# A change to a kernel

A Trainium2 kernel in raw Bass. Each change is traced through the code before it is run; then its result is given, and at the end why.

## The inputs

From the reference program:

~~~python
kernel_name = 'mk_recurrent_d1_jaxref_r8_870a1b'
~~~

The reference program's inputs, by name, type and shape:

~~~text
L0_attn_x: float32 [16, 256, 128]
L0_attn_w_q: float32 [128, 128]
L0_attn_w_k: float32 [8, 128]
L0_attn_w_v: float32 [8, 128]
L0_attn_w_out: float32 [128, 128]
L0_attn_softmax_scale: float32 [1]
L0_ffn_norm_scale: float32 [128]
L0_ffn_gate_w: float32 [128, 8]
L0_ffn_gate_b: float32 [8]
L0_ffn_mlp1_w: float32 [8, 128, 512]
L0_ffn_mlp1_b: float32 [8, 512]
L0_ffn_mlp2_w: float32 [8, 256, 128]
L0_ffn_mlp2_b: float32 [8, 128]
~~~

## The kernel

This version passes the check below. Parts that the changes do not touch are left out, as marked.

~~~python
from contextlib import ExitStack
import numpy as np
import concourse.bass as bass
from concourse import mybir
from concourse.alu_op_type import AluOpType as ALU
ACT = mybir.ActivationFunctionType
F32 = mybir.dt.float32
BF16 = mybir.dt.bfloat16
I32 = mybir.dt.int32
AX = mybir.AxisListType.X
P = 128
B, S, D = 16, 256, 128
HEADS = 16
DK = D // HEADS
TOKENS = B * S
TILES = TOKENS // P
GROUPS = TILES // 4
E, INNER, TOPK = 8, 256, 2
LIMIT, ALPHA, EPS = 7.0, 1.702, 1e-5
UNITS = 2 * B
HU = HEADS // 2
UCOLS = HU * S
CH = 8
KROWS = 9 * DK
MROW = 96
SORTED = TOPK * TOKENS // P + E
PAIRS = SORTED // 2
ROW = D + 4
BIG = 3.0e38
def replicated(ap, times, at):
    dims = [list(d) for d in ap.ap]
    return bass.AP(ap.tensor, ap.offset, dims[:at] + [[0, times]] + dims[at:])
def await_ge(eng, semaphore, value, passed):
    eng.wait_ge(semaphore, value)
    if not isinstance(value, int):
        eng.sem_inc(passed, 1)
def build(nc, x, wq, w24, wout, nscale, gate_b, w1, b1, w2, b2, scale, out):
    ctx = ExitStack()
    with ctx:
        def sb(name, shape, dt=F32):
            return ctx.enter_context(nc.sbuf_tensor(name, shape, dt))
        def sem(name):
            return ctx.enter_context(nc.semaphore(name))
        q_dram = nc.dram_tensor("q_dram", [B, 3, P, S], BF16, kind="Internal").ap()
        bias_dram = nc.dram_tensor("bias_dram", [3, E * 2 * INNER + E * D], BF16, kind="Internal").ap()
        sorted_dram = nc.dram_tensor("sorted_dram", [SORTED * P, ROW], F32, kind="Internal").ap()
        y_dram = nc.dram_tensor("y_dram", [TOPK * TOKENS + SORTED * P, D], F32, kind="Internal").ap()
        x_all = sb("x_all", [P, TILES, D])
        xn_all = sb("xn_all", [P, TILES, D])
        s_all = sb("s_all", [P, TILES, D])
# ... lines 51 to 54 left out
        wout_sb = sb("wout_sb", [P, D])
# ... lines 56 to 63 left out
        ident = sb("ident", [P, P])
        ident_b = sb("ident_b", [P, P], BF16)
        before = sb("before", [P, P], BF16)
        ones_b = sb("ones_b", [P, P], BF16)
# ... lines 68 to 87 left out
        k_exp = sb("k_exp", [P, 2, S], BF16)
        v_use = sb("v_use", [P, 2, 2, 32])
        probs = sb("probs", [P, 2, CH, 512])
# ... lines 91 to 93 left out
        m_T = sb("m_T", [3 * HU, 2, S], BF16)
        o_T = sb("o_T", [P, 2, 512])
        inv_sum = sb("inv_sum", [P, 2, 4, 4])
        o_n = sb("o_n", [P, 2, D])
        o_nT = sb("o_nT", [P, S])
        rs = sb("rs", [P, 10, TILES])
        oh_b = sb("oh_b", [P, TILES * E], BF16)
# ... lines 101 to 108 left out
        rt = s_all[:, 8:TILES, :].rearrange("p (i t) d -> p i (t d)", t=2)
# ... lines 110 to 131 left out
        yb = q_all[:, :].rearrange("p (a t c) -> p a t c", a=4, t=4)
        fb = qs[:, :, :].rearrange("p i c -> p (i c)").bitcast(F32).rearrange("p (a t d) -> p a t d", a=8, t=4)
        ps = ctx.enter_context(nc.psum_tensor("ps", [P, 8, 512], F32))
        ex_bank = [ps[:, 0, :], ps[:, 1, :]]
        mx_bank = [ps[:, 2, :], ps[:, 3, :], ps[:, 6, :]]
        MX_ORDER = ((0, 1, 2, 0, 1, 2, 0, 1), (2, 0, 1, 2, 0, 1, 2, 1))
        pv_bank = [ps[:, 4, :], ps[:, 5, :]]
        misc = ps[:, 7, :]
        names = """x_in0 x_in1 x_in2 x_in3 wp_in w_in w2_in w1_in w24_ok pad_in ident_ok krow_in const_in stat var_ok std_ok ms_ok rms_ok xn_ok xT_ps xT_sb q_ps q_sb kv_ps kv_sb
            krow_ok kst_ps kst_sb v_ok bias_ok bias_w bias_r dve ones_in
            qpart q_w0 q_w1 qs_in0 qs_in1 qs_in2 qs_in3 km_in0 km_in1 ke_in0 ke_in1 v_in0 v_in1
# ... lines 143 to 154 left out
        y_out = [m[f"y_out{i}"] for i in range(4)]
        x_in = [m[f"x_in{i}"] for i in range(4)]
        N_WP, N_W = 4, 5
        QT = TILES // 4
        def f_of(g):
            return fb[:, g % 4, :, :]
        def attention(eng, step):
            for u in range(-2, 4):
                step(u, u)
            with eng.Fori(1, UNITS // 4 - 1) as it:
                for r in range(4):
                    step(4 * it + r, 4 + r)
            for u in range(UNITS - 4, UNITS):
                step(u, u)
        def last_and_first(attend, expert):
            for i in range(3):
                attend(UNITS + i, UNITS + i)
                expert(i - 1, i - 1)
        def experts(eng, step):
            for q in range(2, 8):
                step(q, q)
            with eng.Fori(2, PAIRS // 4 - 1) as it:
                for r in range(4):
                    step(4 * it + r, 8 + r)
            for q in range(PAIRS - 4, PAIRS + 2):
                step(q, q)
        block = ctx.enter_context(nc.Block())
        @block.sync
        def _(sp):
# ... lines 184 to 186 left out
            def load_q(u, n, g, gn):
                await_ge(sp, q_w[gn % 2], 32 * (g // 2) + 32, m["sp_passed"])
                if n >= 4:
                    await_ge(sp, m["exp_ps"], CH * (u - 3), m["sp_passed"])
                src = q_dram[bass.ds(2 * g + (n % 4) // 2, 1)].rearrange("a i (d h) s -> (a i d) (h s)", d=DK)
                src = src[:, (n % 2) * UCOLS:(n % 2 + 1) * UCOLS]
                sp.dma_start(qs[0:KROWS, n % 4, :], replicated(src, 3, 0)).then_inc(qs_in[n % 4], 16)
            def load_k(dst, b, s):
                sp.dma_start(dst, k_stack[:, bass.ds(b * S, S)]).then_inc(s, 16)
            def load_v(b, n):
                sp.dma_start(v_use[:, n % 2, :, :], v_all[:, bass.ds(2 * b, 2), :]).then_inc(v_in[n % 2], 16)
            await_ge(sp, m["ones_in"], 1, m["sp_passed"])
            for u in range(3):
# ... lines 200 to 220 left out
            def turn(u, n):
                if n >= 0:
                    loads(u, n)
                if -1 <= n <= UNITS - 2:
                    await_ge(sp, m["mT_sb"], u + 2, m["sp_passed"])
                    sp.dma_start(qs[MROW:MROW + 3, (n + 1) % 4, :], m_T[:, (n + 1) % 2, :]
                                 ).then_inc(m_in[(n + 1) % 2], 16)
            def loads(u, n):
                if n + 3 < UNITS:
                    load_q(u + 3, n + 3, (u - n % 4) // 4 + (n % 4 + 3) // 4, n // 4 + (n % 4 + 3) // 4)
                if n % 2 == 0 and n // 2 + 2 < B:
                    await_ge(sp, m["max_ps"], CH * (u + 2), m["sp_passed"])
                    if n < 4:
                        sp.wait_ge(m["kst_sb"], 4)
                    load_k(k_max[:, (n // 2) % 2, :], (u - n % 2) // 2 + 2, km_in[(n // 2) % 2])
                if n % 2 == 0 and n // 2 + 1 < B:
                    if n >= 2:
                        await_ge(sp, m["exp_ps"], CH * u, m["sp_passed"])
                    load_k(k_exp[:, (n // 2 + 1) % 2, :], (u - n % 2) // 2 + 1, ke_in[(n // 2 + 1) % 2])
                if n % 2 == 1 and n // 2 + 1 < B:
# ... lines 241 to 266 left out
            def load_sorted(q, n):
                if n >= 4:
                    await_ge(sp, m["xsT_ps"], q - 3, m["sp_passed"])
                    await_ge(sp, m["p_ok"], q - 3, m["sp_passed"])
                    await_ge(sp, m["dest_ok"], 3 * (q - 3), m["sp_passed"])
                sp.dma_start(xs[:, n % 4, :, :],
                             sorted_dram[bass.ds(q * 2 * P, 2 * P), :].rearrange("(t p) c -> p t c", p=P)
                             ).then_inc(xs_in[n % 4], 16)
# ... lines 275 to 292 left out
        def _(pool):
            gp = nc.gpsimd
            count = [0]
            def link(ins):
                count[0] += 1
                ins.then_inc(m["prow"], 1)
                await_ge(pool, m["prow"], count[0], m["pool_passed"])
# ... lines 300 to 345 left out
            PER = 6
# ... lines 347 to 396 left out
            def send(q, n):
                r = n % 4
                await_ge(pool, m["y_ok"], 2 * q + 2, m["pool_passed"])
                for t in range(2):
                    gp.indirect_dma_start(out=y_dram, out_offset=bass.IndirectOffsetOnAxis(ap=dest_i[:, r, t:t + 1], axis=0),
                                          in_=ys[:, r, t, :], in_offset=None).then_inc(y_out[r], 16)
# ... lines 403 to 418 left out
        def _(act):
# ... lines 420 to 434 left out
            for dst, src in others:
                act.dma_start(dst, src).then_inc(m["w_in"], 16)
            def deviation(h):
                act.wait_ge(m["var_ok"], h + 1)
                sc.activation(lnb[:, 3, QT * h:QT * h + QT], lnb[:, 2, QT * h:QT * h + QT], ACT.Sqrt
                              ).then_inc(m["std_ok"], 1)
            def evac_xT(g):
                act.wait_ge(m["xT_ps"], g + 1)
                if g >= 2:
                    act.wait_ge(m["kv_ps"], g - 1)
                sc.activation(xnT[:, g % 2, :], ps[:, g % 2, :], ACT.Copy).then_inc(m["xT_sb"], 1)
            def evac_q(g):
                act.wait_ge(m["q_ps"], g + 1)
                sc.activation(q_all[:, g * 512:(g + 1) * 512], ps[:, 2 + g % 2, :], ACT.Identity,
                              scale=sc_col[:, 0:1]).then_inc(m["q_sb"], 1)
            def evac_kv(g):
                act.wait_ge(m["kv_ps"], g + 1)
                sc.activation(kvg[:, 4 * g:4 * g + 4, :], ps[:, 4 + g % 2, 0:96].rearrange("p (t c) -> p t c", t=4),
                              ACT.Copy).then_inc(m["kv_sb"], 1)
            def evac_kst(i):
                act.wait_ge(m["kst_ps"], i + 1)
                sc.activation(k_stack[:, i * 1024:(i + 1) * 1024], ps[:, 6 + i % 2, :].bitcast(BF16),
                              ACT.Copy).then_inc(m["kst_sb"], 1)
            deviation(0)
            deviation(1)
            act.wait_ge(m["wp_in"], 16 * N_WP)
            for g in range(GROUPS + 1):
                if g < GROUPS:
                    evac_xT(g)
                if g >= 1:
                    evac_q(g - 1)
                    evac_kv(g - 1)
                if g in (1, 3):
                    deviation((g + 3) // 2)
                if g == 6:
                    evac_kst(0)
                    evac_kst(1)
            evac_kst(2)
            evac_kst(3)
            act.wait_ge(m["ms_ok"], 1)
            sc.activation(lnb[:, 5, :], lnb[:, 4, :], ACT.Sqrt).then_inc(m["rms_ok"], 1)
            act.wait_ge(m["e_ok"], 1)
            sc.activation(rs[:, 5, :], rs[:, 4, :], ACT.Exp).then_inc(m["e_exp"], 1)
            def step(u, n):
                if 0 <= n < UNITS:
                    between(u, n)
                    for k in range(CH):
                        act.wait_ge(m["exp_ps"], CH * u + k + 1)
                        if k == 0 and n >= 2:
                            act.wait_ge(m["pv_ok"], u - 1)
                        sc.activation(probs[:, n % 2, k, :], ex_bank[k % 2], ACT.Exp).then_inc(m["exp_ok"], 1)
                        if k == 2:
                            evac_s(u, n)
                        if k == 4 and n <= UNITS - 2:
                            evac_m(u, n)
                        if k == 7:
                            evac_on(u, n)
                else:
                    evac_s(u, n)
                    between(u, n)
                    if -1 <= n <= UNITS - 2:
                        evac_m(u, n)
                    evac_on(u, n)
            def between(u, n):
                if 0 <= n - 2 < UNITS:
                    act.wait_ge(m["pv_ok"], u - 1)
                    if n - 2 >= 2:
                        act.wait_ge(m["oT_ps"], u - 3)
                    sc.activation(o_T[:, n % 2, :], pv_bank[n % 2], ACT.Copy).then_inc(m["oT_sb"], 1)
            def evac_m(u, n):
                act.wait_ge(m["mT_ps"], u + 2)
                if n + 1 >= 2:
                    act.wait_ge(m_in[(n + 1) % 2], 16 * ((u + 1 - (n + 1) % 2) // 2))
                sc.activation(m_T[:, (n + 1) % 2, :], misc.bitcast(BF16)[0:3 * HU, 0:S], ACT.Copy
                              ).then_inc(m["mT_sb"], 1)
            def evac_on(u, n):
                if n % 2 == 1 and 0 <= n - 3 < UNITS:
                    act.wait_ge(m["onT_ps"], (u - 1) // 2)
                    sc.activation(o_nT[:, :], misc[:, 0:S], ACT.Copy).then_inc(m["onT_sb"], 1)
            def evac_s(u, n):
                if n % 2 == 0 and 0 <= n - 4 < UNITS:
                    act.wait_ge(m["s_ps"], (u - 2) // 2)
                    if n == 4:
                        act.wait_ge(m["route_ok"], 1)
                    sc.activation(s_all[:, bass.ds(u - 4, 2), :], misc[:, 0:2 * D].rearrange("p (t d) -> p t d", t=2),
                                  ACT.Copy, scale=0.5).then_inc(m["s_ok"], 1)
            attention(act, step)
            def expert(q, n):
                if 0 <= n - 2 < PAIRS:
                    act.wait_ge(m["hT_ps"], q - 1)
                    if n - 2 >= 1:
                        act.wait_ge(m["y_ps"], q - 2)
                    sc.activation(hT, ps[:, 5, :], ACT.Copy, scale=0.5).then_inc(m["hT_sb"], 1)
                if 0 <= n + 1 < PAIRS:
                    act.wait_ge(m["xsT_ps"], q + 2)
                    if n == -1:
                        act.wait_ge(m["pv_ok"], UNITS - 1)
                    if n + 1 >= 2:
                        act.wait_ge(m["h_ps"], q)
                    sc.activation(xT[:, (n + 1) % 2, :], ps[:, 6, 0:256], ACT.Copy).then_inc(m["xsT_sb"], 1)
                if 0 <= n < PAIRS:
                    act.wait_ge(m["g_ok"], q + 1)
                    if n >= 2:
                        act.wait_ge(m["gt_ok"], q - 1)
                    sc.activation(th[:, n % 2, :], glu[:, n % 2, :], ACT.Tanh, scale=ALPHA / 2).then_inc(m["th_ok"], 1)
                if 0 <= n - 2 < PAIRS:
                    act.wait_ge(m["y_ps"], q - 1)
                    act.wait_ge(m["p_ok"], q - 1)
                    if n - 2 >= 4:
                        act.wait_ge(y_out[(n - 2) % 4], 32 * ((q - 2 - (n - 2) % 4) // 4))
                    for t in range(2):
                        sc.activation(ys[:, (n - 2) % 4, t, :], ps[:, 4, t * D:(t + 1) * D], ACT.Identity,
                                      scale=p_st[:, (n - 2) % 4, t:t + 1]).then_inc(m["y_ok"], 1)
            last_and_first(step, expert)
            experts(act, expert)
            for g in range(GROUPS):
                act.wait_ge(m["f_ok"], g + 1)
                sc.activation(fb[:, 4 + g % 4, :, :], f_of(g), ACT.Tanh, scale=0.5).then_inc(m["fth_ok"], 1)
        @block.tensor
        def _(pe):
# ... lines 555 to 558 left out
            def turn_keys(i):
                pe.wait_ge(m["krow_ok"], i // 2 + 1)
                if i >= 2:
                    pe.wait_ge(m["kst_sb"], i - 1)
                for t in range(8):
                    last = te.transpose(ps[:, 6 + i % 2, :].bitcast(BF16)[:, t * P:(t + 1) * P],
                                        k_rows[:, 8 * i + t, :], ident_b[:, :])
                last.then_inc(m["kst_ps"], 1)
            for g in range(GROUPS + 1):
# ... lines 568 to 574 left out
                if g >= 1:
                    r = (g - 1) % 2
                    pe.wait_ge(m["xT_sb"], g)
                    if g >= 3:
                        pe.wait_ge(m["q_sb"], g - 2)
                        pe.wait_ge(m["kv_sb"], g - 2)
                    te.matmul(ps[:, 2 + r, :], wq_sb[:, :], xnT[:, r, :], start=True, stop=True).then_inc(m["q_ps"], 1)
                    for t in range(4):
                        last = te.matmul(ps[:, 4 + r, t * 24:(t + 1) * 24], xnT[:, r, t * P:(t + 1) * P],
# ... lines 584 to 593 left out
            pe.wait_ge(m["kst_sb"], 4)
            pe.wait_ge(m["q_sb"], GROUPS)
            pe.wait_ge(m["xT_sb"], GROUPS)
            def scores_exp(u, n, k):
                tt, j = k // 4, k % 4
                if k == 0:
                    pe.wait_ge(m_in[n % 2], 16 * ((u - n % 2) // 2) + 16)
                    pe.wait_ge(ke_in[(n // 2) % 2], 16 * ((u - n % 4) // 4) + 16)
                if n > 0 or k >= 2:
                    pe.wait_ge(m["exp_ok"], CH * u + k - 1)
                te.matmul(ex_bank[k % 2], k_exp[:, (n // 2) % 2, tt * P:(tt + 1) * P],
                          qs[:, n % 4, j * 512:(j + 1) * 512], start=True, stop=True).then_inc(m["exp_ps"], 1)
            def scores_max(u, n, k):
                st, j = k // 4, k % 4
                if k == 0:
                    pe.wait_ge(qs_in[n % 4], 16 * ((u - n % 4) // 4) + 16)
                    pe.wait_ge(km_in[(n // 2) % 2], 16 * ((u - n % 4) // 4) + 16)
                bank = MX_ORDER[n % 2][k]
                before_it = (MX_ORDER[1 - n % 2] + MX_ORDER[n % 2][:k])[::-1].index(bank)
                if n > 0 or k > before_it:
                    pe.wait_ge(m["max_ok"], CH * u + k - before_it)
                for e in range(2):
                    at = (2 * j + e) * S + st * P
                    last = te.matmul(mx_bank[bank][:, e * S:(e + 1) * S], qs[0:MROW, n % 4, at:at + P],
                                     k_max[0:MROW, (n // 2) % 2, :], start=True, stop=True)
                last.then_inc(m["max_ps"], 1)
            def values(v, n, tt):
                if tt == 0:
                    pe.wait_ge(m["exp_ok"], CH * v + CH)
                    pe.wait_ge(v_in[(n // 2) % 2], 16 * ((v - n % 4) // 4) + 16)
                    if n >= 2:
                        pe.wait_ge(m["on_ok"], 2 * (v - 1))
                    if n == 1:
                        pe.wait_ge(m["rank_sb"], 1)
                for j in range(4):
                    last = te.matmul(pv_bank[n % 2][32 * j:32 * j + 32, :], v_use[:, (n // 2) % 2, tt, :],
                                     probs[:, n % 2, 4 * tt + j, :], start=(tt == 0), stop=(tt == 1))
                if tt == 1:
                    last.then_inc(m["pv_ok"], 1)
            def turn_m(u, n):
                if not -1 <= n <= UNITS - 2:
                    return
                pe.wait_ge(m["mpart"], 5 * (u + 2))
                if n % 2 == 0 and n >= 4:
                    pe.wait_ge(m["s_ok"], (u - 2) // 2)
                elif n >= 0:
                    pe.wait_ge(m["mT_sb"], u + 1)
                for st in range(2):
                    last = te.transpose(misc.bitcast(BF16)[0:3 * HU, st * P:(st + 1) * P],
                                        m_parts[:, (n + 1) % 2, st, :, :].rearrange("p i h -> p (i h)"), ident_b[:, :])
                last.then_inc(m["mT_ps"], 1)
            def ranks():
                pe.wait_ge(m["oh_ok"], 1)
                te.matmul(pv_bank[1][:, 0:256], before[:, :], oh_b[:, :], start=True, stop=True)
                te.matmul(pv_bank[1][:, 256:512], ones_b[:, :], oh_b[:, :], start=True, stop=True
                          ).then_inc(m["rank_ps"], 1)
            def turn_o(u, n):
                if 0 <= n - 2 < UNITS:
                    pe.wait_ge(m["oT_sb"], u - 1)
                    for i in range(4):
                        last = te.transpose(pv_bank[n % 2][:, i * P:(i + 1) * P], o_T[:, n % 2, i * P:(i + 1) * P], ident[:, :])
                    last.then_inc(m["oT_ps"], 1)
            def turn_on(u, n):
                if n % 2 == 1 and 0 <= n - 3 < UNITS:
                    pe.wait_ge(m["on_ok"], 2 * (u - 1))
                    pe.wait_ge(m["mT_sb"], (u + 2) if n <= UNITS - 2 else UNITS)
                    for st in range(2):
                        last = te.transpose(misc[:, st * P:(st + 1) * P], o_n[:, st, :], ident[:, :])
                    last.then_inc(m["onT_ps"], 1)
            def project(u, n):
                if n % 2 == 0 and 0 <= n - 4 < UNITS:
                    pe.wait_ge(m["onT_sb"], (u - 2) // 2)
                    for st in range(2):
                        last = te.matmul(misc[:, st * D:(st + 1) * D], o_nT[:, st * P:(st + 1) * P], wout_sb[:, :],
                                         start=True, stop=True)
                    last.then_inc(m["s_ps"], 1)
            def step(u, n):
                for k in range(CH):
                    if 0 <= n < UNITS:
                        scores_exp(u, n, k)
                    if n + 2 < UNITS:
                        scores_max(u + 2, n + 2, k)
                    if k == 0:
                        project(u, n)
                    if k == 2:
                        turn_o(u, n)
                        if n == 1:
                            ranks()
                    if k == 4:
                        turn_m(u, n)
                    if k == 3:
                        if 0 <= n - 1 < UNITS:
                            values(u - 1, n - 1, 0)
                    if k == 6:
                        turn_on(u, n)
                    if k == 7 and 0 <= n - 1 < UNITS:
                        values(u - 1, n - 1, 1)
            attention(pe, step)
            packed = [None, None]
            def expert(q, n):
                if n == -1:
                    pe.wait_ge(m["max_ok"], CH * UNITS)
                if n == 0:
                    pe.wait_ge(m["exp_ok"], CH * UNITS)
                    pe.wait_ge(m["bias_r"], 16)
                    pe.wait_ge(m["w1_in"], 64)
                    pe.wait_ge(m["w2_in"], 16)
                if n == 2:
                    pe.wait_ge(m["on_ok"], 2 * UNITS)
                if n >= 0 and n % 4 == 0:
                    for h in range(2):
                        if h == 1 or n < PAIRS:
                            packed[h] = pe.value_load(eid_i[0:1, h, bass.ds((q - n % 4) // 4, 1)],
                                                      min_val=0, max_val=8 ** 8 - 1)
                if 0 <= n - 2 < PAIRS:
                    r = n % 2
                    pe.wait_ge(m["hid_ok"], q - 1)
                    if n - 2 >= 1:
                        pe.wait_ge(m["hT_sb"], q - 2)
                    for i in range(4):
                        last = te.transpose(ps[:, 5, i * P:(i + 1) * P], hid[:, r, i * P:(i + 1) * P], ident[:, :])
                    last.then_inc(m["hT_ps"], 1)
                if 0 <= n + 1 < PAIRS:
                    pe.wait_ge(xs_in[(n + 1) % 4], 16 * ((q + 1 - (n + 1) % 4) // 4) + 16)
                    if n + 1 >= 1:
                        pe.wait_ge(m["xsT_sb"], q + 1)
                    for t in range(2):
                        last = te.transpose(ps[:, 6, t * P:(t + 1) * P], xs[:, (n + 1) % 4, t, 0:D], ident[:, :])
                    last.then_inc(m["xsT_ps"], 1)
                if 0 <= n < PAIRS:
                    if n >= 2:
                        pe.wait_ge(m["l_ok"], q - 1)
                    await_ge(pe, m["xsT_sb"], q + 1, m["pe_passed"])
                    for t in range(2):
                        e = pe.snap((packed[0] >> (3 * (2 * (n % 4) + t))) & (E - 1))
                        bank = ps[:, 2 * (n % 2) + t, :]
                        te.matmul(bank, ones_b[0:3, :], bias_rows[:, bass.ds(e * 2 * INNER, 2 * INNER)], start=True, stop=False)
                        last = te.matmul(bank, xT[:, n % 2, t * P:(t + 1) * P], w1_sb[:, bass.ds(e * 2 * INNER, 2 * INNER)],
                                         start=False, stop=True)
                    last.then_inc(m["h_ps"], 1)
                if 0 <= n - 2 < PAIRS:
                    if n - 2 >= 1:
                        pe.wait_ge(m["y_ok"], 2 * (q - 2))
                    await_ge(pe, m["hT_sb"], q - 1, m["pe_passed"])
                    for t in range(2):
                        e = pe.snap((packed[1] >> (3 * (2 * (n % 4) + t))) & (E - 1))
                        yt = ps[:, 4, t * D:(t + 1) * D]
                        te.matmul(yt, ones_b[0:3, :], bias_rows[:, bass.ds(e * D + E * 2 * INNER, D)], start=True, stop=False)
                        for c in range(2):
                            last = te.matmul(yt, hT[:, (2 * t + c) * P:(2 * t + c + 1) * P],
                                             w2_sb[:, bass.ds(e * 2 * D + c * D, D)], start=False, stop=(c == 1))
                    last.then_inc(m["y_ps"], 1)
# ... lines 746 to 748 left out
        def _(dve):
            ve = nc.vector
            count = [0]
            def link(ins):
                count[0] += 1
                ins.then_inc(m["dve"], 1)
                dve.wait_ge(m["dve"], count[0])
            def statistics(h):
                dve.wait_ge(x_in[h], 16)
                for t in range(QT * h, QT * h + QT):
                    last = ve.bn_stats(st6[:, t, :], x_all[:, t, :])
                last.then_inc(m["stat"], 1)
                dve.wait_ge(m["stat"], 2 * h + 1)
                for t in range(QT * h, QT * h + QT):
                    last = ve.bn_aggr(mv[:, t, :], st6[:, t, :])
                last.then_inc(m["stat"], 1)
                dve.wait_ge(m["stat"], 2 * h + 2)
                ve.tensor_scalar(lnb[:, 2, QT * h:QT * h + QT], mv[:, QT * h:QT * h + QT, 1], EPS, None, ALU.add
                                 ).then_inc(m["var_ok"], 1)
            def norm(h):
                dve.wait_ge(m["std_ok"], h + 1)
                link(ve.reciprocal(lnb[:, 0, QT * h:QT * h + QT], lnb[:, 3, QT * h:QT * h + QT]))
                for t in range(QT * h, QT * h + QT):
                    ve.tensor_scalar(xn_all[:, t, :], x_all[:, t, :], mv[:, t, 0:1], lnb[:, 0, t:t + 1],
                                     ALU.subtract, ALU.mult).then_inc(m["xn_ok"], 1)
            def key_rows(h):
                a, b = 16 * h, 16 * h + 16
                dve.wait_ge(m["kv_sb"], 4 * h + 4)
                kf = kvg[:, a:b, E:E + DK]
                link(ve.tensor_copy(k_p[:, 0, a:b, :], kf))
                link(ve.tensor_tensor(k_rest[:, 0, a:b, :], kf, k_p[:, 0, a:b, :], ALU.subtract))
                link(ve.tensor_copy(k_p[:, 1, a:b, :], k_rest[:, 0, a:b, :]))
                link(ve.tensor_tensor(k_p[:, 2, a:b, :], k_rest[:, 0, a:b, :], k_p[:, 1, a:b, :], ALU.subtract))
                for jj in range(3):
                    at = 3 * jj * DK
                    last = ve.tensor_copy(k_rows[:, a:b, at:at + 3 * DK].rearrange("p t (i d) -> p t i d", i=3),
                                          replicated(k_p[:, jj, a:b, :], 3, 2))
                last.then_inc(m["krow_ok"], 1)
                ve.tensor_copy(v_all[:, a:b, 0:DK], kvg[:, a:b, E + DK:24]).then_inc(m["v_ok"], 1)
            statistics(0)
            statistics(1)
            norm(0)
            dve.wait_ge(m["wp_in"], 16 * N_WP)
            ve.tensor_scalar(w24_sb[:, 0:E], w24_sb[:, 0:E], ns_col[:, 0:1], None, ALU.mult).then_inc(m["w24_ok"], 1)
            norm(1)
            statistics(2)
            norm(2)
            statistics(3)
            dve.wait_ge(m["krow_in"], 2)
            key_rows(0)
            norm(3)
            key_rows(1)
            link(ve.tensor_tensor(lnb[:, 6, :], mv[:, :, 1], rstd, ALU.mult))
            link(ve.tensor_tensor(lnb[:, 7, :], lnb[:, 6, :], rstd, ALU.mult))
# ... lines 803 to 808 left out
            def t3(i):
                return rt[:, i, :].rearrange("p (t e) -> p t e", e=E)
            def over_e(col):
                return replicated(col, E, 2)
            def over_t(row):
                return replicated(row, TILES, 1)
            dve.wait_ge(m["const_in"], 2)
            def best_two():
# ... lines 817 to 845 left out
                yield
                ve.tensor_tensor(oh_b[:, :], rt[:, 4, :], rt[:, 8, :], ALU.add).then_inc(m["oh_ok"], 1)
                dve.wait_ge(m["e_exp"], 1)
                link(ve.tensor_scalar(rs[:, 6, :], rs[:, 5, :], 1.0, None, ALU.add))
# ... lines 850 to 854 left out
            def sorted_places():
                pad = 16 * E
                tot = t3(0)
                rank = t3(1)
                dve.wait_ge(m["rank_ps"], 1)
                ve.tensor_copy(rt[:, 1, :], pv_bank[1][:, 0:256])
                ve.tensor_copy(rt[:, 0, :], pv_bank[1][:, 256:512]).then_inc(m["rank_sb"], 1)
                dve.wait_ge(m["rank_sb"], 1)
                link(ve.tensor_copy(scan[:, 0, pad:], tot.rearrange("p t e -> p (t e)")))
                yield
# ... lines 865 to 912 left out
            def route(n, k):
                if n < 1:
                    next(routing[0], None)
                elif n > 1 or k >= 4:
                    next(routing[1], None)
            def normalise(u, n):
                if not 0 <= n - 2 < UNITS:
                    return
                c = n % 2
                ov = pv_bank[c].rearrange("p (e t j d) -> p e t j d", e=2, t=2, j=4)
                dve.wait_ge(m["oT_ps"], u - 1)
                if n >= 3:
                    dve.wait_ge(m["on_ok"], 2 * (u - 2))
                ve.reciprocal(inv_sum[:, c, :, :], pv_bank[c].rearrange("p (i j d) -> p i j d", i=4, j=4)[:, :, :, DK]
                              ).then_inc(m["inv_ok"], 1)
                dve.wait_ge(m["inv_ok"], u - 1)
                if c == 0 and n >= 4:
                    dve.wait_ge(m["onT_ps"], (u - 2) // 2)
                for st in range(2):
                    dst = o_n[:, st, :].rearrange("p (c j e d) -> p c e j d", c=2, j=4, e=2)[:, c, :, :, :]
                    inv = inv_sum[:, c, :, :].rearrange("p (e t) j -> p e t j", e=2)[:, :, st, :]
                    ve.tensor_tensor(dst, ov[:, :, st, :, 0:DK], replicated(inv, DK, 3), ALU.mult
                                     ).then_inc(m["on_ok"], 1)
            def split_m(u, n, stage):
                r = n % 2
                mx = maxes[:, r, :, :]
                if stage == 0:
                    dve.wait_ge(m["max_ok"], CH * u + CH)
                    if n >= 2:
                        dve.wait_ge(m["mT_ps"], u - 1)
                    ve.tensor_scalar(m_parts[:, r, :, 0, :], mx, -1.0, None, ALU.mult).then_inc(m["mpart"], 1)
                elif stage == 1:
                    dve.wait_ge(m["mpart"], 5 * u + 1)
                    ve.tensor_tensor(m_rest[:, r, 0, :, :], mx, m_parts[:, r, :, 0, :], ALU.add).then_inc(m["mpart"], 1)
                    dve.wait_ge(m["mpart"], 5 * u + 2)
                    ve.tensor_scalar(m_parts[:, r, :, 1, :], m_rest[:, r, 0, :, :], -1.0, None, ALU.mult
                                     ).then_inc(m["mpart"], 1)
                else:
                    dve.wait_ge(m["mpart"], 5 * u + 3)
                    ve.tensor_tensor(m_rest[:, r, 1, :, :], m_rest[:, r, 0, :, :], m_parts[:, r, :, 1, :], ALU.add
                                     ).then_inc(m["mpart"], 1)
                    dve.wait_ge(m["mpart"], 5 * u + 4)
                    ve.tensor_scalar(m_parts[:, r, :, 2, :], m_rest[:, r, 1, :, :], -1.0, None, ALU.mult
                                     ).then_inc(m["mpart"], 1)
            def step(u, n):
                if n + 2 < UNITS:
                    for k in range(CH):
                        st, j = k // 4, k % 4
                        dve.wait_ge(m["max_ps"], CH * (u + 2) + k + 1)
                        ve.tensor_reduce(maxes[:, n % 2, st, 2 * j:2 * j + 2],
                                         mx_bank[MX_ORDER[n % 2][k]].rearrange("p (e t) -> p e t", e=2), AX, ALU.max
                                         ).then_inc(m["max_ok"], 1)
                        if n < 4:
                            route(n, k)
                        if k < 2 and n > -2:
                            split_m(u + 1, n + 1, k + 1)
                        if k == 4:
                            normalise(u, n)
                    split_m(u + 2, n + 2, 0)
                    if n == 3:
                        for _ in routing[1]:
                            pass
                else:
                    if n == UNITS - 2:
                        split_m(u + 1, n + 1, 1)
                        split_m(u + 1, n + 1, 2)
                    normalise(u, n)
            attention(dve, step)
            def expert(q, n):
                if not 0 <= n < PAIRS:
                    return
                r = n % 2
                hb = ps[:, 2 * r:2 * r + 2, :]
                g3 = glu[:, r, :].rearrange("p (t c) -> p t c", t=2)
                l3 = lin[:, r, :].rearrange("p (t c) -> p t c", t=2)
                dve.wait_ge(m["h_ps"], q + 1)
                if n == 0:
                    dve.wait_ge(m["pv_ok"], UNITS)
                if n >= 2:
                    dve.wait_ge(m["gt_ok"], q - 1)
                    dve.wait_ge(m["hid_ok"], q - 1)
                ve.tensor_scalar(g3, hb[:, :, 0:INNER], LIMIT, None, ALU.min).then_inc(m["g_ok"], 1)
                ve.tensor_scalar(l3, hb[:, :, INNER:], LIMIT, -LIMIT, ALU.min, ALU.max).then_inc(m["l_ok"], 1)
                dve.wait_ge(m["g_ok"], q + 1)
                dve.wait_ge(m["th_ok"], q + 1)
                ve.scalar_tensor_tensor(gt[:, r, :], th[:, r, :], 1.0, glu[:, r, :], ALU.add, ALU.mult).then_inc(m["gt_ok"], 1)
                dve.wait_ge(m["gt_ok"], q + 1)
                dve.wait_ge(m["l_ok"], q + 1)
                if n >= 2:
                    dve.wait_ge(m["hT_ps"], q - 1)
                ve.scalar_tensor_tensor(hid[:, r, :], lin[:, r, :], 1.0, gt[:, r, :], ALU.add, ALU.mult).then_inc(m["hid_ok"], 1)
            last_and_first(step, expert)
            experts(dve, expert)
            dve.wait_ge(m["s_ok"], B)
            def add_up(g, choice):
                f = f_of(g)
                if choice == 0:
                    dve.wait_ge(yb_in[g % 4], 16 * (g // 4) + 16)
                    if g >= 4:
                        dve.wait_ge(m["o_ok"], g - 3)
                    ve.tensor_tensor(f, xn_all[:, 4 * g:4 * g + 4, :], yb[:, g % 4, :, 0:D], ALU.add).then_inc(m["fy_ok"], 1)
                else:
                    dve.wait_ge(m["fy_ok"], g + 1)
                    ve.tensor_tensor(f, f, yb[:, g % 4, :, D:2 * D], ALU.add).then_inc(m["f_ok"], 1)
            add_up(0, 0)
            add_up(0, 1)
            for g in range(GROUPS):
# ... lines 1020 to 1027 left out
                dve.wait_ge(m["silu_ok"], g + 1)
                ve.tensor_tensor(f, f, s_all[:, 4 * g:4 * g + 4, :], ALU.mult).then_inc(m["so_ok"], 1)
def kernel(L0_attn_x, L0_attn_w_q, L0_attn_w_k, L0_attn_w_v, L0_attn_w_out, L0_attn_softmax_scale,
           L0_ffn_norm_scale, L0_ffn_gate_w, L0_ffn_gate_b, L0_ffn_mlp1_w, L0_ffn_mlp1_b, L0_ffn_mlp2_w,
# ... lines 1032 to 1054 left out
    args = [nc.dram_tensor(k, v.shape, mybir.dt.from_np(v.dtype), kind="ExternalInput").ap() for k, v in arrays.items()]
    out = nc.dram_tensor("out_0", (TOKENS, D), F32, kind="ExternalOutput").ap()
# ... lines 1057 to 1060 left out
~~~

## The check

Each version is built for the chip and then run in the instruction-level simulator with its race detector on. The run must end, and the outputs must be finite and agree with the reference within bounds. A version can fail by a data race, a semaphore race, a deadlock, NaN or inf, wrong values, a read of memory that it has not written, or a refusal by the build. The simulator fills memory that was never written with NaN and refuses most reads of bytes that still belong to an earlier tile.

## Change 1, to the kernel above

~~~diff
--- before.py
+++ after.py
@@ -132,11 +132,12 @@
         yb = q_all[:, :].rearrange("p (a t c) -> p a t c", a=4, t=4)
         fb = qs[:, :, :].rearrange("p i c -> p (i c)").bitcast(F32).rearrange("p (a t d) -> p a t d", a=8, t=4)
         ps = ctx.enter_context(nc.psum_tensor("ps", [P, 8, 512], F32))
-        ex_bank = [ps[:, 0, :], ps[:, 1, :]]
+        ex_bank = [ps[:, 0, :], ps[:, 1, :], ps[:, 5, :]]
         mx_bank = [ps[:, 2, :], ps[:, 3, :], ps[:, 6, :]]
-        MX_ORDER = ((0, 1, 2, 0, 1, 2, 0, 1), (2, 0, 1, 2, 0, 1, 2, 1))
-        pv_bank = [ps[:, 4, :], ps[:, 5, :]]
-        misc = ps[:, 7, :]
+        BANKS = ((0, 1, 2, 0, 1, 2, 0, 1), (2, 0, 1, 2, 0, 1, 2, 1))
+        pv_bank = ps[:, 4, :]
+        onT_ps, s_ps = ps[:, 7, 0:S], ps[:, 7, 0:2 * D]
+        mT_ps = ps[:, 7, S:S + S // 2].bitcast(BF16)[0:3 * HU, :]
         names = """x_in0 x_in1 x_in2 x_in3 wp_in w_in w2_in w1_in w24_ok pad_in ident_ok krow_in const_in stat var_ok std_ok ms_ok rms_ok xn_ok xT_ps xT_sb q_ps q_sb kv_ps kv_sb
             krow_ok kst_ps kst_sb v_ok bias_ok bias_w bias_r dve ones_in
             qpart q_w0 q_w1 qs_in0 qs_in1 qs_in2 qs_in3 km_in0 km_in1 ke_in0 ke_in1 v_in0 v_in1
@@ -155,6 +156,7 @@
         y_out = [m[f"y_out{i}"] for i in range(4)]
         x_in = [m[f"x_in{i}"] for i in range(4)]
         N_WP, N_W = 4, 5
+        NORM_AT = 3
         QT = TILES // 4
         def f_of(g):
             return fb[:, g % 4, :, :]
@@ -464,8 +466,8 @@
                 if g >= 1:
                     evac_q(g - 1)
                     evac_kv(g - 1)
-                if g in (1, 3):
-                    deviation((g + 3) // 2)
+                if g in (1, 2):
+                    deviation(g + 1)
                 if g == 6:
                     evac_kst(0)
                     evac_kst(1)
@@ -482,7 +484,7 @@
                         act.wait_ge(m["exp_ps"], CH * u + k + 1)
                         if k == 0 and n >= 2:
                             act.wait_ge(m["pv_ok"], u - 1)
-                        sc.activation(probs[:, n % 2, k, :], ex_bank[k % 2], ACT.Exp).then_inc(m["exp_ok"], 1)
+                        sc.activation(probs[:, n % 2, k, :], ex_bank[BANKS[n % 2][k]], ACT.Exp).then_inc(m["exp_ok"], 1)
                         if k == 2:
                             evac_s(u, n)
                         if k == 4 and n <= UNITS - 2:
@@ -500,23 +502,23 @@
                     act.wait_ge(m["pv_ok"], u - 1)
                     if n - 2 >= 2:
                         act.wait_ge(m["oT_ps"], u - 3)
-                    sc.activation(o_T[:, n % 2, :], pv_bank[n % 2], ACT.Copy).then_inc(m["oT_sb"], 1)
+                    sc.activation(o_T[:, n % 2, :], pv_bank, ACT.Copy).then_inc(m["oT_sb"], 1)
             def evac_m(u, n):
                 act.wait_ge(m["mT_ps"], u + 2)
                 if n + 1 >= 2:
                     act.wait_ge(m_in[(n + 1) % 2], 16 * ((u + 1 - (n + 1) % 2) // 2))
-                sc.activation(m_T[:, (n + 1) % 2, :], misc.bitcast(BF16)[0:3 * HU, 0:S], ACT.Copy
+                sc.activation(m_T[:, (n + 1) % 2, :], mT_ps, ACT.Copy
                               ).then_inc(m["mT_sb"], 1)
             def evac_on(u, n):
                 if n % 2 == 1 and 0 <= n - 3 < UNITS:
                     act.wait_ge(m["onT_ps"], (u - 1) // 2)
-                    sc.activation(o_nT[:, :], misc[:, 0:S], ACT.Copy).then_inc(m["onT_sb"], 1)
+                    sc.activation(o_nT[:, :], onT_ps, ACT.Copy).then_inc(m["onT_sb"], 1)
             def evac_s(u, n):
                 if n % 2 == 0 and 0 <= n - 4 < UNITS:
                     act.wait_ge(m["s_ps"], (u - 2) // 2)
                     if n == 4:
                         act.wait_ge(m["route_ok"], 1)
-                    sc.activation(s_all[:, bass.ds(u - 4, 2), :], misc[:, 0:2 * D].rearrange("p (t d) -> p t d", t=2),
+                    sc.activation(s_all[:, bass.ds(u - 4, 2), :], s_ps.rearrange("p (t d) -> p t d", t=2),
                                   ACT.Copy, scale=0.5).then_inc(m["s_ok"], 1)
             attention(act, step)
             def expert(q, n):
@@ -594,24 +596,26 @@
             pe.wait_ge(m["kst_sb"], 4)
             pe.wait_ge(m["q_sb"], GROUPS)
             pe.wait_ge(m["xT_sb"], GROUPS)
+            def chunks_since(n, k):
+                return 1 + (BANKS[1 - n % 2] + BANKS[n % 2][:k])[::-1].index(BANKS[n % 2][k])
             def scores_exp(u, n, k):
                 tt, j = k // 4, k % 4
                 if k == 0:
                     pe.wait_ge(m_in[n % 2], 16 * ((u - n % 2) // 2) + 16)
                     pe.wait_ge(ke_in[(n // 2) % 2], 16 * ((u - n % 4) // 4) + 16)
-                if n > 0 or k >= 2:
-                    pe.wait_ge(m["exp_ok"], CH * u + k - 1)
-                te.matmul(ex_bank[k % 2], k_exp[:, (n // 2) % 2, tt * P:(tt + 1) * P],
+                bank, since = BANKS[n % 2][k], chunks_since(n, k)
+                if n > 0 or k >= since:
+                    pe.wait_ge(m["exp_ok"], CH * u + k - since + 1)
+                te.matmul(ex_bank[bank], k_exp[:, (n // 2) % 2, tt * P:(tt + 1) * P],
                           qs[:, n % 4, j * 512:(j + 1) * 512], start=True, stop=True).then_inc(m["exp_ps"], 1)
             def scores_max(u, n, k):
                 st, j = k // 4, k % 4
                 if k == 0:
                     pe.wait_ge(qs_in[n % 4], 16 * ((u - n % 4) // 4) + 16)
                     pe.wait_ge(km_in[(n // 2) % 2], 16 * ((u - n % 4) // 4) + 16)
-                bank = MX_ORDER[n % 2][k]
-                before_it = (MX_ORDER[1 - n % 2] + MX_ORDER[n % 2][:k])[::-1].index(bank)
-                if n > 0 or k > before_it:
-                    pe.wait_ge(m["max_ok"], CH * u + k - before_it)
+                bank, since = BANKS[n % 2][k], chunks_since(n, k)
+                if n > 0 or k >= since:
+                    pe.wait_ge(m["max_ok"], CH * u + k - since + 1)
                 for e in range(2):
                     at = (2 * j + e) * S + st * P
                     last = te.matmul(mx_bank[bank][:, e * S:(e + 1) * S], qs[0:MROW, n % 4, at:at + P],
@@ -621,12 +625,12 @@
                 if tt == 0:
                     pe.wait_ge(m["exp_ok"], CH * v + CH)
                     pe.wait_ge(v_in[(n // 2) % 2], 16 * ((v - n % 4) // 4) + 16)
-                    if n >= 2:
-                        pe.wait_ge(m["on_ok"], 2 * (v - 1))
-                    if n == 1:
+                    if n >= 1:
+                        pe.wait_ge(m["on_ok"], 2 * v)
+                    if n == 0:
                         pe.wait_ge(m["rank_sb"], 1)
                 for j in range(4):
-                    last = te.matmul(pv_bank[n % 2][32 * j:32 * j + 32, :], v_use[:, (n // 2) % 2, tt, :],
+                    last = te.matmul(pv_bank[32 * j:32 * j + 32, :], v_use[:, (n // 2) % 2, tt, :],
                                      probs[:, n % 2, 4 * tt + j, :], start=(tt == 0), stop=(tt == 1))
                 if tt == 1:
                     last.then_inc(m["pv_ok"], 1)
@@ -634,37 +638,36 @@
                 if not -1 <= n <= UNITS - 2:
                     return
                 pe.wait_ge(m["mpart"], 5 * (u + 2))
-                if n % 2 == 0 and n >= 4:
-                    pe.wait_ge(m["s_ok"], (u - 2) // 2)
-                elif n >= 0:
+                if n >= 0:
                     pe.wait_ge(m["mT_sb"], u + 1)
                 for st in range(2):
-                    last = te.transpose(misc.bitcast(BF16)[0:3 * HU, st * P:(st + 1) * P],
+                    last = te.transpose(mT_ps[:, st * P:(st + 1) * P],
                                         m_parts[:, (n + 1) % 2, st, :, :].rearrange("p i h -> p (i h)"), ident_b[:, :])
                 last.then_inc(m["mT_ps"], 1)
             def ranks():
                 pe.wait_ge(m["oh_ok"], 1)
-                te.matmul(pv_bank[1][:, 0:256], before[:, :], oh_b[:, :], start=True, stop=True)
-                te.matmul(pv_bank[1][:, 256:512], ones_b[:, :], oh_b[:, :], start=True, stop=True
+                te.matmul(pv_bank[:, 0:256], before[:, :], oh_b[:, :], start=True, stop=True)
+                te.matmul(pv_bank[:, 256:512], ones_b[:, :], oh_b[:, :], start=True, stop=True
                           ).then_inc(m["rank_ps"], 1)
             def turn_o(u, n):
                 if 0 <= n - 2 < UNITS:
                     pe.wait_ge(m["oT_sb"], u - 1)
                     for i in range(4):
-                        last = te.transpose(pv_bank[n % 2][:, i * P:(i + 1) * P], o_T[:, n % 2, i * P:(i + 1) * P], ident[:, :])
+                        last = te.transpose(pv_bank[:, i * P:(i + 1) * P], o_T[:, n % 2, i * P:(i + 1) * P], ident[:, :])
                     last.then_inc(m["oT_ps"], 1)
             def turn_on(u, n):
                 if n % 2 == 1 and 0 <= n - 3 < UNITS:
                     pe.wait_ge(m["on_ok"], 2 * (u - 1))
-                    pe.wait_ge(m["mT_sb"], (u + 2) if n <= UNITS - 2 else UNITS)
+                    if n >= 5:
+                        pe.wait_ge(m["s_ok"], (u - 3) // 2)
                     for st in range(2):
-                        last = te.transpose(misc[:, st * P:(st + 1) * P], o_n[:, st, :], ident[:, :])
+                        last = te.transpose(onT_ps[:, st * P:(st + 1) * P], o_n[:, st, :], ident[:, :])
                     last.then_inc(m["onT_ps"], 1)
             def project(u, n):
                 if n % 2 == 0 and 0 <= n - 4 < UNITS:
                     pe.wait_ge(m["onT_sb"], (u - 2) // 2)
                     for st in range(2):
-                        last = te.matmul(misc[:, st * D:(st + 1) * D], o_nT[:, st * P:(st + 1) * P], wout_sb[:, :],
+                        last = te.matmul(s_ps[:, st * D:(st + 1) * D], o_nT[:, st * P:(st + 1) * P], wout_sb[:, :],
                                          start=True, stop=True)
                     last.then_inc(m["s_ps"], 1)
             def step(u, n):
@@ -681,13 +684,10 @@
                             ranks()
                     if k == 4:
                         turn_m(u, n)
-                    if k == 3:
-                        if 0 <= n - 1 < UNITS:
-                            values(u - 1, n - 1, 0)
-                    if k == 6:
+                    if k == 5:
                         turn_on(u, n)
-                    if k == 7 and 0 <= n - 1 < UNITS:
-                        values(u - 1, n - 1, 1)
+                    if k >= 6 and 0 <= n - 1 < UNITS:
+                        values(u - 1, n - 1, k - 6)
             attention(pe, step)
             packed = [None, None]
             def expert(q, n):
@@ -792,11 +792,11 @@
             ve.tensor_scalar(w24_sb[:, 0:E], w24_sb[:, 0:E], ns_col[:, 0:1], None, ALU.mult).then_inc(m["w24_ok"], 1)
             norm(1)
             statistics(2)
+            statistics(3)
             norm(2)
-            statistics(3)
+            norm(3)
             dve.wait_ge(m["krow_in"], 2)
             key_rows(0)
-            norm(3)
             key_rows(1)
             link(ve.tensor_tensor(lnb[:, 6, :], mv[:, :, 1], rstd, ALU.mult))
             link(ve.tensor_tensor(lnb[:, 7, :], lnb[:, 6, :], rstd, ALU.mult))
@@ -857,8 +857,8 @@
                 tot = t3(0)
                 rank = t3(1)
                 dve.wait_ge(m["rank_ps"], 1)
-                ve.tensor_copy(rt[:, 1, :], pv_bank[1][:, 0:256])
-                ve.tensor_copy(rt[:, 0, :], pv_bank[1][:, 256:512]).then_inc(m["rank_sb"], 1)
+                ve.tensor_copy(rt[:, 1, :], pv_bank[:, 0:256])
+                ve.tensor_copy(rt[:, 0, :], pv_bank[:, 256:512]).then_inc(m["rank_sb"], 1)
                 dve.wait_ge(m["rank_sb"], 1)
                 link(ve.tensor_copy(scan[:, 0, pad:], tot.rearrange("p t e -> p (t e)")))
                 yield
@@ -915,16 +915,18 @@
                     next(routing[0], None)
                 elif n > 1 or k >= 4:
                     next(routing[1], None)
-            def normalise(u, n):
+            def normalise(u, n, stage):
                 if not 0 <= n - 2 < UNITS:
                     return
                 c = n % 2
-                ov = pv_bank[c].rearrange("p (e t j d) -> p e t j d", e=2, t=2, j=4)
-                dve.wait_ge(m["oT_ps"], u - 1)
-                if n >= 3:
-                    dve.wait_ge(m["on_ok"], 2 * (u - 2))
-                ve.reciprocal(inv_sum[:, c, :, :], pv_bank[c].rearrange("p (i j d) -> p i j d", i=4, j=4)[:, :, :, DK]
-                              ).then_inc(m["inv_ok"], 1)
+                ov = pv_bank.rearrange("p (e t j d) -> p e t j d", e=2, t=2, j=4)
+                if stage == 0:
+                    dve.wait_ge(m["oT_ps"], u - 1)
+                    if n >= 3:
+                        dve.wait_ge(m["on_ok"], 2 * (u - 2))
+                    ve.reciprocal(inv_sum[:, c, :, :], pv_bank.rearrange("p (i j d) -> p i j d", i=4, j=4)[:, :, :, DK]
+                                  ).then_inc(m["inv_ok"], 1)
+                    return
                 dve.wait_ge(m["inv_ok"], u - 1)
                 if c == 0 and n >= 4:
                     dve.wait_ge(m["onT_ps"], (u - 2) // 2)
@@ -960,14 +962,14 @@
                         st, j = k // 4, k % 4
                         dve.wait_ge(m["max_ps"], CH * (u + 2) + k + 1)
                         ve.tensor_reduce(maxes[:, n % 2, st, 2 * j:2 * j + 2],
-                                         mx_bank[MX_ORDER[n % 2][k]].rearrange("p (e t) -> p e t", e=2), AX, ALU.max
+                                         mx_bank[BANKS[n % 2][k]].rearrange("p (e t) -> p e t", e=2), AX, ALU.max
                                          ).then_inc(m["max_ok"], 1)
                         if n < 4:
                             route(n, k)
                         if k < 2 and n > -2:
                             split_m(u + 1, n + 1, k + 1)
-                        if k == 4:
-                            normalise(u, n)
+                        if k in (NORM_AT, NORM_AT + 1):
+                            normalise(u, n, k - NORM_AT)
                     split_m(u + 2, n + 2, 0)
                     if n == 3:
                         for _ in routing[1]:
@@ -976,7 +978,8 @@
                     if n == UNITS - 2:
                         split_m(u + 1, n + 1, 1)
                         split_m(u + 1, n + 1, 2)
-                    normalise(u, n)
+                    normalise(u, n, 0)
+                    normalise(u, n, 1)
             attention(dve, step)
             def expert(q, n):
                 if not 0 <= n < PAIRS:
~~~

### Trace

1. Hunks, in order.
- Banks: `ex_bank` gains bank 5. `pv_bank` becomes bank 4 alone. Bank 7 is split into `onT_ps`/`s_ps` (fp32 columns 0:256) and `mT_ps` (columns 256:384 as bf16, partitions 0:24). `MX_ORDER` is renamed `BANKS`.
- `NORM_AT = 3`.
- ACT: `deviation(2)` and `deviation(3)` run at g=1 and g=2.
- ACT: Exp reads `ex_bank[BANKS..]`; the evacuations use the new names.
- PE: `chunks_since` sets the `exp_ok` and `max_ok` waits.
- `values`: waits `on_ok >= 2*v`, and `rank_sb` at n==0.
- `turn_m` loses its `s_ok` wait. `turn_on` loses its `mT_sb` wait and gains an `s_ok` wait.
- PE step: `turn_on` at k=5, `values` at k=6 and 7.
- DVE prologue is reordered.
- `sorted_places` reads bank 4.
- `normalise` is split into stages at k=3 and k=4.

2. Prologue: is there a cycle? The DVE order is statistics(2), statistics(3), norm(2), norm(3). ACT at g=1 runs evac_xT(1), evac_q(0), evac_kv(0), then deviation(2), which waits `var_ok >= 3`. `var_ok` 3 and 4 come before `norm(2)` and need only `x_in`, `wp_in`, norm(0) and norm(1). With QT=8, groups 0 to 3 need only norm(0) and norm(1). At g=2, deviation(3) follows evac_xT(2). `key_rows(0)` waits `kv_sb >= 4` after norm(3), by which point all of xn exists. No cycle appears. Part of the PE loop (lines 568 to 574) is left out.

3. `chunks_since`. For n even, k=0: the odd order reversed is 1,2,1,0, bank 0 is at index 3, since=4. The wait is `exp_ok >= 8u-3`, which covers chunk 4 of the previous unit, the last user of bank 0. For n odd, k=0: bank 2, the even order reversed is 1,0,2, since=3, wait `8u-2`, covering chunk 5 of the previous unit, which is bank 2. For n=0, k=2: since=4, so no wait. For `scores_max`, since = before_it+1, so those values are unchanged.

4. First use of bank 5 as an exp bank: its earlier reader is `evac_kv(7)`, bank 4+1. PE waits `kst_sb >= 4` before attention. That semaphore is raised by `evac_kst(3)`, which ACT's strict FIFO queue places after evac_kv(7), so this access is ordered. Last use: `hT` transposes into bank 5 at expert n=2, after `exp_ok >= CH*UNITS` at expert n==0.

5. Single `pv_bank`. In PE step n, `values(n-1)` writes at k=6,7. ACT's `between(n+1)` waits `pv_ok >= u-1` and copies the bank. `turn_o` at step n+1, k=2, waits `oT_sb`. DVE normalises at step n+1, k=3,4. The next `values` call, with v=n, waits `on_ok >= 2v`; on_ok counts 2 per unit, so units 0 to v-1 are done. For v=1 the wait is 2, produced in DVE step 2 at k=4. That stage needs `max_ps` chunk 4 of step 2, which PE issues before k=6. The chain closes.

6. `ranks` at PE step 1, k=2, writes bank 4. `values(0,0,0)` at step 1, k=6, waits `rank_sb >= 1`. DVE calls `next(routing[1])` at n=1, k=4, which needs `max_ps` chunk 4 of step 1, issued before k=6. The first segment of `sorted_places` increments `rank_sb`. The creation of `routing` is left out. On the printed lines there is no cycle. Expert `y` matmuls into bank 4 at n=2 follow `on_ok >= 2*UNITS`.

7. Bank 7 now holds two regions. The Trainium skill's page "PSUM — Partial Sum Buffer" states that two engines on one bank × quadrant collide even at disjoint columns, so the guard must be by bank and not by address. `mT_ps` lies in quadrant 0. `s_ps` and `onT_ps` span all 128 partitions. They overlap in bank 7, quadrant 0.

8. `turn_m` at step n=4, k=4, against `evac_s(4)`. PE runs `project` at k=0, giving `s_ps`=1. ACT, after exp k=2, waits `s_ps >= 1` and `route_ok`, then reads `s_ps`. The old line `pe.wait_ge(m["s_ok"], (u - 2) // 2)` is gone. What still orders PE's transposes after that read?
- `mpart >= 30`: DVE's split_m stage 2 at step 4, k=1, which does not depend on evac_s.
- `mT_sb >= 5`: from ACT step 3.
- `scores_exp(4,4,4)`: bank 1, reversed prefix 0,2,1, since=3, wait `exp_ok >= 32+4-3+1 = 34`. That is exp chunk k=1 only.
- `turn_o` at k=2: `oT_sb >= 3`, from `between(4)`, which comes before the exps.
- `scores_max`: waits on DVE's `max_ok`.

`evac_s` comes after exp k=2 (count 35), and no wait reaches beyond it. PE's write to bank 7 is therefore unordered with ACT's read of bank 7, quadrant 0. This repeats at every even n from 4 to 30.

9. `turn_on` at odd n=3, k=5, against `evac_m(3)`. PE's `turn_m` at k=4 gives `mT_ps`=5. ACT, after exp k=4, waits for it and reads `mT_ps`. The old wait `mT_sb >= u+2` is removed, and the new `s_ok` wait applies only for n>=5.
- `scores_exp(3,3,5)`: the odd order prefix is 2,0,1,2,0, bank 1, reversed 0,2,1, since=3. The wait is `exp_ok >= 24+5-2 = 27`, which is exp k=2.
- `on_ok >= 4`: from DVE step 3, k=4. It needs `oT_ps` and `max_ps`, nothing from ACT past `between(3)`.

So `turn_on`'s transposes into columns 0:256 of bank 7 follow directly behind the `turn_m` transposes, just as ACT is released to read `mT_ps` in the same bank and quadrant. Nothing orders them, and the two accesses fall in the same time window. This comes earlier than step 8's case.

10. Byte-level checks in bank 7.
- `turn_on(5)` waits `s_ok >= 1`, the read by `evac_s(4)`.
- `project(4)` waits `onT_sb >= 1`.
- `turn_m` waits `mT_sb >= u+1`, the previous `evac_m`.
- `evac_m` and `evac_on` wait on their producers.

No two unordered accesses share bytes. The bf16 transposes write 128-element runs at byte 1024 onward, aligned and even. Nothing in bank 7 accumulates, so cleared written-bits do no harm.

11. `normalise` stages. `inv_ok >= u-1` stays ahead of the multiplies. The wait `onT_ps >= (u-2)//2` at n=4 is 1, given by `turn_on(3)` earlier. In the tail, steps 30 to 33 call both stages in order. In `values`, the four column groups start at tt=0 in separate quadrants and accumulate at tt=1, with no other bank-4 write between k=6 and k=7.

12. Weighing. Counts, prologue, bank 4 and bank 5 close. The open faults are bank conflicts in bank 7: PE `turn_on` against ACT `evac_m`, first at step 3 (step 9), then PE `turn_m` against ACT `evac_s` from step 4 (step 8). Both lack an ordering on every schedule. The bytes are disjoint, so a pass would need the detector to ignore bank × quadrant conflicts. The forecast is a data race in the form of a PSUM bank conflict on bank 7.

Verdict before the run: it fails with a data race (chance of passing: 14 in 100).

### Result

The version failed with a data race.

~~~text
PsumBankConflict: PSUM bank conflict (core 0): PE WRITE(ps) and the earlier Activation READ(ps) both use PSUM bank 7, partitions 0-31, and nothing orders them: the earlier instruction is Activation instruction #79 and engine PE is only synchronized with Activation instructions through #76.
Prior Instruction I-1589 : ACT Activation wait:S[m_in0]>=32 out=[dt.bfloat16@m_T_set:[[512, 24], [1, 256]]] in=[dt.bfloat16@ps_set+7680:[[8192, 24], [1, 256]], 0, 1, 0] func=ActivationFunctionType.Copy  update:S[mT_sb]++1
Current Instruction I-2620 :  PE Matmult wait:S[on_ok]>=4 out=[dt.float32@ps_set+3584:[[4096, 128], [1, 128]]] in=[dt.float32@ident_set:[[128, 128], [1, 128]], dt.float32@o_n_set:[[256, 128], [1, 128]]] start_tensor_calc=True stop_tensor_calc=True is_transpose=True tile_size=(128, 128) tile_position=(0, 0) 
~~~

## Trying a fix

Step 9 found it: `on_ok >= 4` marks `turn_on(3)`, `m_in0 >= 32` marks `evac_m(3)`, Activation #79; #76 is exp k=2, the last one PE has waited for. The repair must supply `mT_sb >= u + 2` there, and `s_ok` in `turn_m` for step 8's slip.

~~~diff
--- before.py
+++ after.py
@@ -639,4 +639,6 @@
                     return
                 pe.wait_ge(m["mpart"], 5 * (u + 2))
+                if n % 2 == 0 and n >= 4:
+                    pe.wait_ge(m["s_ok"], (u - 2) // 2)
                 if n >= 0:
                     pe.wait_ge(m["mT_sb"], u + 1)
@@ -659,4 +661,5 @@
                 if n % 2 == 1 and 0 <= n - 3 < UNITS:
                     pe.wait_ge(m["on_ok"], 2 * (u - 1))
+                    pe.wait_ge(m["mT_sb"], (u + 2) if n <= UNITS - 2 else UNITS)
                     if n >= 5:
                         pe.wait_ge(m["s_ok"], (u - 3) // 2)
~~~

Each PE write to bank 7 now follows the last ACT read there; `project` already waits `onT_sb`. The new waits close no cycle: `evac_m` needs exp k=4 and `turn_m`, both ahead of k=5 on PE, and `evac_s` needs exp k=2 and `project`, both ahead of k=4. `mT_sb` ends at `UNITS`, which the tail asks for. The left-out routing and prologue lines remain a risk, as does a hidden fault in the single bank 4. Chance of passing: 88 in 100.

The patched version passed the check.

The run confirms that the two waits close the reported conflict and leave none that the check finds; neither was tested alone, and the patched version was not run on a chip. It cures the fault. It gives up the overlap that the split of bank 7 sought: both dropped orders are back. The retained `mT_sb` wait at even n and `s_ok` wait in `turn_on` add none, since ACT's queue order or `on_ok` already supplies them.

## Why change 1 failed

The deciding rule is the message's: same bank, same partitions 0-31, nothing ordering the two engines. The Trainium skill's page "PSUM — Partial Sum Buffer" agrees: disjoint columns do not help, and colliding reads mostly return wrong data, so a chip would be harmed whenever the two overlap. Before the change, `turn_on` waited for `evac_m` through `mT_sb`, and `turn_m` waited for `evac_s` through `s_ok`.

The trace in hindsight. The forecast was right, and step 9 decided it. Two of its clauses are false without changing its conclusion. `on_ok >= 4` does need ACT work past `between(3)`, because `max_ps` chunk 4 follows PE's wait `exp_ok >= 26` (exp k=1), which still falls short of `evac_m`. And the k=5 score matmuls stand between `turn_m` and `turn_on`, so the transposes do not follow directly.

The first result settles step 12's doubt: the detector does flag bank × quadrant conflicts at disjoint bytes. Step 8's second fault recounts (`mpart >= 30`, `exp_ok >= 34`), but no run reported it; the patched version orders that pair with the `s_ok` wait in `turn_m`. Step 2 rested on the left-out part of the PE loop, and step 6 on the left-out creation of `routing` and parts of `best_two`.

To carry over. When a change splits one PSUM bank into regions at disjoint columns and drops the waits that serialised it, pair each access to that bank with every access by another engine to any region of the same bank and quadrant, reads and writes alike. Recount which wait value actually reaches past the earlier access.
